# A change to a kernel

A Trainium2 kernel in raw Bass. Each change is traced through the code before it is run; then its result is given, and at the end why.

## The inputs

The reference program's inputs, by name, type and shape:

~~~text
L0_attn_x: float32 [4, 256, 256]
L0_attn_Wq: float32 [256, 256]
L0_attn_Wkv_down: float32 [64, 256]
L0_attn_Wk_up: float32 [256, 64]
L0_attn_Wv_up: float32 [256, 64]
L0_attn_Wo: float32 [256, 256]
L0_ffn_w_fc: float32 [1024, 256]
L0_ffn_w_proj: float32 [256, 1024]
~~~

## The kernel

This version passes the check below. Parts that the changes do not touch are left out, as marked.

~~~python
import concourse.bass as bass
from concourse import mybir
from contextlib import ExitStack
B, T, C, L, H, F = 4, 256, 256, 64, 16, 1024
HD = C // H
P = 128
WINDOW, SINK = 64, 4
TT_ = T // P
CC = C // P
FC = F // P
G = 4
NT = H // G
BLK = 64
VW = HD + 1
QB = 128.0
LN_EPS, FFN_EPS = 1e-5, 1e-6
BIAS_ROWS = BLK + 2 * H + SINK
# ... lines 18 to 21 left out
def layer_kernel(nc, x, wq, wkv, wku, wvu, wo, wfc, wproj, c_idf, c_idh, c_idb, c_mask0, c_mask1,
# ... lines 23 to 27 left out
    AX = mybir.AxisListType
    ctx = ExitStack()
    with ctx:
        def sb(name, shape, dt):
            return ctx.enter_context(nc.sbuf_tensor(name, shape, dt))
        def sem(name):
            return ctx.enter_context(nc.semaphore(name))
        idf = sb("idf", [P, P], fp32)
# ... lines 36 to 40 left out
        bias = sb("bias", [BIAS_ROWS, 2 * H + 1, P], bf16)
# ... lines 42 to 46 left out
        neghalf = sb("neghalf", [P, 5], fp32)
# ... lines 48 to 55 left out
        wkvT = sb("wkvT", [P, 2, CC, L], fp16)
# ... lines 57 to 70 left out
        sq = sb("sq", [P, 5], fp32)
        rsq = sb("rsq", [P, 5], fp32)
        root = sb("root", [P, 5], fp32)
        sc = sb("sc", [P, 5], fp32)
        rr = sb("rr", [P, 2], fp32)
        un = sb("un", [P, 2], fp32)
        xin = sb("xin", [P, TT_, C], fp32)
        st1 = sb("st1", [P, TT_, 6], fp32)
        mv1 = sb("mv1", [P, TT_, 2], fp32)
        ve1 = sb("ve1", [P, TT_], fp32)
        rs1 = sb("rs1", [P, TT_], fp32)
        xn = sb("xn", [P, TT_, C], fp32)
        st2 = sb("st2", [P, TT_, 6], fp32)
        mv2 = sb("mv2", [P, TT_, 2], fp32)
        ve2 = sb("ve2", [P, TT_], fp32)
        rs2 = sb("rs2", [P, TT_], fp32)
        cx = sb("cx", [P, TT_, C], fp32)
        gx = sb("gx", [P, TT_], fp32)
        gxr = sb("gxr", [P, TT_], fp32)
        ga1 = sb("ga1", [P, TT_], fp32)
        a1 = sb("a1", [P, TT_], fp32)
        txs = sb("txs", [P, TT_, C], fp32)
        xhT = sb("xhT", [P, CC, T], fp16)
        xlT = sb("xlT", [P, CC, T], fp16)
        thT = sb("thT", [P, CC, T], fp16)
        tlT = sb("tlT", [P, CC, T], fp16)
# ... lines 97 to 115 left out
        E32 = sb("E32", [P, 2, 2, 2 * T], fp32)
        EH = sb("EH", [P, G, NT, T], fp16)
        EL = sb("EL", [P, G, NT, T], fp16)
        ES32 = sb("ES32", [H * SINK, T], fp32)
        ESH = sb("ESH", [H * SINK, T], fp16)
        ESL = sb("ESL", [H * SINK, T], fp16)
        rden = sb("rden", [P, TT_, H], fp32)
# ... lines 123 to 128 left out
        gl = sb("gl", [P, TT_, F], fp32)
# ... lines 130 to 133 left out
        nmh = sb("nmh", [P, TT_], fp32)
        ch = sb("ch", [P, TT_, F], fp32)
# ... lines 136 to 142 left out
        ring = [ctx.enter_context(nc.psum_tensor(f"ring{i}", [P, 2, 512], fp32)) for i in range(3)]
        aux = ctx.enter_context(nc.psum_tensor("aux", [P, 512], fp32))
        acc = ctx.enter_context(nc.psum_tensor("acc", [P, 512], fp32))
# ... lines 146 to 152 left out
        ld_x = stage("ld_x", 16); ld_res = stage("ld_res", 16); st_out = primed_stage("st_out", 16)
# ... lines 154 to 159 left out
        pool_pro = sem("pool_pro")
        tr_x = stage("tr_x", 1); mm_lat = stage("mm_lat", 1); mm_q = stage("mm_q", 1)
        mm_k = stage("mm_k", 1); mm_v = stage("mm_v", 1); mm_vs = stage("mm_vs", 1)
        xh_ok = stage("xh_ok", 1); xl_ok = stage("xl_ok", 1); th_ok = stage("th_ok", 1); tl_ok = stage("tl_ok", 1)
# ... lines 164 to 166 left out
        var1 = stage("var1", TT_); rstd1 = stage("rstd1", 1); xn_ok = stage("xn_ok", TT_)
        gx_ok = stage("gx_ok", TT_); tx_ok = stage("tx_ok", TT_); a1_ok = stage("a1_ok", 1)
        pool_f = stage("pool_f", 4)
        s1 = stage("s1", 6); s1s = stage("s1s", 1); red1 = primed_stage("red1", 6); red1s = stage("red1s", 1)
        m_ok = stage("m_ok", 2); mT = primed_stage("mT", 1); mT_ok = stage("mT_ok", 1)
        s2 = stage("s2", 4); s2s = primed_stage("s2s", 1); ex = primed_stage("ex", 4); exh = stage("exh", 4); el_ok = primed_stage("el_ok", 4); exs = stage("exs", 2); els = stage("els", 1)
        pv = primed_stage("pv", TT_); y_ok = stage("y_ok", TT_); tr_y = primed_stage("tr_y", 1)
# ... lines 174 to 178 left out
        DF, DB = 9, 11
        dve_f = stage("dve_f", DF); dve_b = stage("dve_b", DB)
        def wait(eng, st, b, k=None):
            s, per, start = st
            v = b * per + (per if k is None else k) + start
            if not isinstance(v, int) or v > start:
                eng.wait_ge(s, v)
        def wait_before(eng, st, b):
            wait(eng, st, b, 0)
        def wait_apart(eng, st, b, k=None):
            wait(eng, st, b, k)
            if not isinstance(b, int):
                eng.sem_inc(passed, 1)
        x_v = x.rearrange("b (i p) c -> b p i c", p=P)
        out_v = out.rearrange("b (i p) c -> b p i c", p=P)
# ... lines 194 to 201 stand in the diff
        NU = len(USES)
        assert NU % 3 == 0
        AT = {(n, i): u for u, (n, i, _) in enumerate(USES)}
        def take(eng, name, i, b, back, front):
            u = AT[(name, i)]
            v, cur = u, True
            while True:
# ... lines 209 to 221 left out
                for st, k in USES[v][2]:
                    if cur:
                        wait(eng, st, b + 1 if is_front else b, k)
                    elif is_front:
                        wait(eng, st, b, k)
                    else:
                        wait_before(eng, st, b)
# ... lines 229 to 238 stand in the diff
            sp.dma_start(idf[:], c_idf).then_inc(ld_id, 16)
            sp.dma_start(xin[:], x_v[0]).then_inc(ld_x[0], 16)
            sp.dma_start(wfc_r[:], wfc.rearrange("(c p) k -> p c k", p=P)).then_inc(ld_wf, 16)
            sp.dma_start(wpr_r[:], wproj.rearrange("(c p) k -> p c k", p=P)).then_inc(ld_wp, 16)
            for dst, src in ((rowlo, c_rowlo), (gmask, c_gmask), (vsmask, c_vsmask), (idh, c_idh), (VSH, c_vsones),
                             (idb, c_idb), (mask0, c_mask0), (mask1, c_mask1), (msink, c_msink), (mov, c_mov),
# ... lines 245 to 254 stand in the diff
                    wait(sp, o_ok, b)
                    sp.dma_start(out_v[b], ob[:]).then_inc(st_out[0], 16)
            schedule(sp, body)
            wait(sp, st_out, B - 1)
        @block.gpsimd
        def _(pool):
            for n, (dst, v) in enumerate(((neghalf, -0.5), (wsq, 0.0), (ones, 1.0), (BDH, 0.0), (BDL, 0.0),
                                          (VH, 1.0), (VL, 0.0), (VSL, 0.0))):
                nc.gpsimd.memset(dst[:], v).then_inc(memsets, 1)
# ... lines 264 to 273 stand in the diff
                wait(pool, exh, b, r + 1)
                if r == 0:
                    wait_before(pool, pv, b)
# ... lines 277 to 310 stand in the diff
                        wait(pool, pool_b, b, 3 * i + 1)
                        nc.gpsimd.tensor_tensor(rsh[:, i:i + 1], veh[:, i:i + 1], neghalf[:, 0:1], ALU.pow).then_inc(pool_b[0], 1)
                        wait(pool, pool_b, b, 3 * i + 2)
                        nc.gpsimd.tensor_tensor(ga2[:, i:i + 1], rsh[:, i:i + 1], gh[:, i:i + 1], ALU.mult).then_inc(pool_b[0], 1)
                        if i == 0:
# ... lines 316 to 321 stand in the diff
            for n, (dst, src) in enumerate(((wq_r[:], wq.rearrange("(c p) k -> p c k", p=P)), (wkv_r[:], wkv),
                                            (wku_r[:], wku.rearrange("(c p) k -> p c k", p=P)),
                                            (wvu_r[:], wvu.rearrange("(c p) k -> p c k", p=P)),
                                            (wo_r[:], wo.rearrange("(c p) k -> p c k", p=P)))):
                act.dma_start(dst, src).then_inc(ld_w[n], 16)
            for n, w in enumerate((wq_r, wkv_r, wku_r, wvu_r, wo_r)):
# ... lines 328 to 330 left out
                rows = w.shape[0]
# ... lines 332 to 335 left out
            for c in range(CC):
                nc.scalar.activation(wqT[:, 0, c, :, :, :], ring[0][:, c, 0:C].rearrange("p (h e) -> p h e", h=H).unsqueeze(2).to_broadcast([P, H, 2, HD]),
                                     ACT.Copy, scale=sc[:, 0:1]).then_inc(w_ev, 1)
            act.wait_ge(w_tr, 2)
            nc.scalar.activation(wkvT[:, 0], ring[1][:, 0, 0:CC * L].rearrange("p (c l) -> p c l", c=CC), ACT.Copy, scale=sc[:, 1:2]).then_inc(w_ev, 1)
            nc.scalar.activation(wkT[:, 0], ring[1][0:L, 1, 0:C].rearrange("p (h e) -> p h e", h=H).unsqueeze(2).to_broadcast([L, H, 2, HD]),
                                 ACT.Copy, scale=sc[0:L, 2:3]).then_inc(w_ev, 1)
# ... lines 343 to 350 stand in the diff
                        if i == 0:
                            wait(act, a1_ok, b)
# ... lines 353 to 377 stand in the diff
                    if back:
                        wait(act, mm_q, b)
                    nc.scalar.activation(xhT[:], src[:, 0, :].rearrange("p (c t) -> p c t", c=CC), ACT.Copy).then_inc(xh_ok[0], 1)
                    if back:
                        wait(act, fc, b)
# ... lines 383 to 394 stand in the diff
                    nc.scalar.activation(qh[:], ring[AT[("f_q", 0)] % 3][:].rearrange("p a n -> p (a n)"), ACT.Copy).then_inc(qh_ok[0], 1)
                    wait(act, mm_k, f)
                    if back:
                        wait(act, s2s, b)
                    nc.scalar.activation(KH[:].rearrange("p t n -> p (t n)"), ring[AT[("f_k", 0)] % 3][:].rearrange("p a n -> p (a n)"),
                                         ACT.Copy, scale=KV_SCALE).then_inc(kh_ok[0], 1)
# ... lines 401 to 405 left out
                    slot = ring[AT[("f_v", 0)] % 3]
# ... lines 407 to 431 left out
        def _(dve):
# ... lines 433 to 440 left out
            def scale_factors():
                dve.wait_ge(w_sqtot, 1)
                nc.vector.tensor_scalar(sq[:], acc[:, 0:10].rearrange("p (a c) -> p a c", a=5)[:, :, 0], LEAST, None, ALU.max).then_inc(bounds, 1)
                dve.wait_ge(roots, 1)
                nc.vector.tensor_scalar(sc[:], rsq[:], NORM, None, ALU.mult).then_inc(scales, 1)
                did_pro(nc.vector.tensor_scalar(rr[:, 0:1], root[:, 0:1], root[:, 2:3], 1.0 / (NORM ** 2 * HD ** 0.5), ALU.mult, ALU.mult))
                did_pro(nc.vector.tensor_scalar(rr[:, 1:2], root[:, 4:5], root[:, 3:4], NORM ** -2, ALU.mult, ALU.mult))
                settle_pro()
                nc.vector.tensor_scalar(un[:], rr[:], root[:, 1:2], 1.0 / (NORM * KV_SCALE), ALU.mult, ALU.mult).then_inc(undo, 1)
            def weight_low_halves():
                def low(ev, k, lo, src, hi):
                    dve.wait_ge(w_ev, ev)
                    nc.vector.scalar_tensor_tensor(out=lo, in0=src, scalar=sc[0:src.shape[0], k:k + 1], in1=hi,
                                                   op0=ALU.mult, op1=ALU.subtract).then_inc(w_lo, 1)
                for c in range(CC):
                    for d in range(2):
                        low(1 + c, 0, wqT[:, 1, c, :, d, :], ring[0][:, c, 0:C].rearrange("p (h e) -> p h e", h=H), wqT[:, 0, c, :, d, :])
                low(3, 1, wkvT[:, 1], ring[1][:, 0, 0:CC * L].rearrange("p (c l) -> p c l", c=CC), wkvT[:, 0])
                for d in range(2):
                    low(5, 2, wkT[:, 1, :, d, :], ring[1][0:L, 1, 0:C].rearrange("p (h e) -> p h e", h=H), wkT[:, 0, :, d, :])
                low(5, 3, wvT[:, 1], ring[1][0:L, 1, C:2 * C], wvT[:, 0])
                low(6, 4, woT[:, 1], ring[2][:, :, 0:C], woT[:, 0])
            def weight_sums():
                dve.wait_ge(ld_wf, 16)
                nc.vector.tensor_reduce(out=wsum[:, 0, :], in_=wfc_r[:], axis=AX.X, op=ALU.add,
                                        apply_absolute_value=True).then_inc(w_abs, 1)
# ... lines 467 to 476 left out
            def ternary(n):
# ... lines 478 to 480 left out
                nc.vector.scalar_tensor_tensor(out=tern[:, n], in0=w, scalar=thr[:, n:n + 1], in1=neg_t[:, n],
                                               op0=ALU.is_gt, op1=ALU.subtract).then_inc(w_tern, 1)
            def second_transposed():
# ... lines 484 to 497 stand in the diff
                        src = ring[AT[("p1", r)] % 3]
                        if r < 2:
                            nc.vector.tensor_reduce(out=mx[:, 0, 8 * r:8 * r + 8], in_=src[:].rearrange("p a (t k) -> p (a t) k", t=NT),
                                                    axis=AX.X, op=ALU.max).then_inc(red1[0], 1)
                        else:
                            gp, tp = divmod(r - 2, 2)
                            o = mx[:, 1, :].rearrange("p (g t) -> p g t", g=G)[:, 2 * gp:2 * gp + 2, 2 * tp:2 * tp + 2]
                            nc.vector.tensor_reduce(out=o, in_=src[:, :, 0:2 * (T - BLK)].rearrange("p a (t k) -> p a t k", t=2),
                                                    axis=AX.X, op=ALU.max).then_inc(red1[0], 1)
                    wait(dve, s1s, b)
                    nc.vector.tensor_reduce(out=flat(smx), in_=aux[:, 0:TT_ * H * SINK].rearrange("p (h s) -> p h s", s=SINK),
                                            axis=AX.X, op=ALU.max).then_inc(red1s[0], 1)
# ... lines 510 to 512 left out
                    settle("b")
                    wait_before(dve, mT, b)
                    nc.vector.tensor_scalar(mhl[:, :, 0, :], mm[:], -1.0, None, ALU.mult).then_inc(m_ok[0], 1)
                    wait(dve, m_ok, b, 1)
                    nc.vector.scalar_tensor_tensor(out=mhl[:, :, 1, :], in0=mm[:], scalar=-1.0, in1=mhl[:, :, 0, :],
                                                   op0=ALU.mult, op1=ALU.subtract).then_inc(m_ok[0], 1)
# ... lines 519 to 563 stand in the diff
                        for j in range(2):
                            did(nc.vector.bn_stats(sth[:, i, j, :], gl[:, i, 512 * j:512 * j + 512]), "b")
                        settle("b", wait_apart)
# ... lines 567 to 572 stand in the diff
                            wait_before(dve, a2_ok, b)
                        nc.vector.tensor_reduce(out=gh[:, i:i + 1], in_=ch[:, i, :], axis=AX.X, op=ALU.max,
                                                apply_absolute_value=True).then_inc(gh_ok[0], 1)
                        wait(dve, gh_ok, b, i + 1)
                        did(nc.vector.reciprocal(ghr[:, i:i + 1], gh[:, i:i + 1]), "b")
# ... lines 578 to 603 stand in the diff
                        ternary(0)
                    wait(dve, qh_ok, f)
# ... lines 606 to 612 left out
                    nc.vector.scalar_tensor_tensor(out=flat(KL), in0=ring[AT[("f_k", 0)] % 3][:].rearrange("p a n -> p (a n)"), scalar=KV_SCALE,
                                                   in1=flat(KH), op0=ALU.mult, op1=ALU.subtract).then_inc(kl_ok[0], 1)
                    wait(dve, kl_ok, f)
                    for d, s in ((BDH, KH), (BDL, KL)):
                        o = flat(d).rearrange("p (t n) -> p t n", t=NT)
# ... lines 618 to 623 stand in the diff
                                                   op0=ALU.mult, op1=ALU.subtract).then_inc(v_ok[0], 1)
                    wait(dve, mm_vs, f)
                    nc.vector.scalar_tensor_tensor(out=vs32[:], in0=aux[0:H * SINK, 0:C].rearrange("p (h d) -> p h d", h=H), scalar=KV_SCALE,
                                                   in1=vsmask[:].unsqueeze(2).to_broadcast([H * SINK, H, HD]), op0=ALU.mult, op1=ALU.mult).then_inc(vs_ok[0], 1)
                    wait(dve, vs_ok, f, 1)
                    nc.vector.tensor_copy(VSH[:, :, 0:HD], vs32[:]).then_inc(vs_ok[0], 1)
                    wait(dve, vs_ok, f, 2)
                    nc.vector.tensor_tensor(VSL[:, :, 0:HD], vs32[:], VSH[:, :, 0:HD], ALU.subtract).then_inc(vs_ok[0], 1)
# ... lines 632 to 637 stand in the diff
                        nc.vector.tensor_tensor(t2l[:, i].rearrange("p k n -> p (k n)"), ring[AT[("t2T", i)] % 3][:].rearrange("p a n -> p (a n)"),
                                                t2h[:, i].rearrange("p k n -> p (k n)"), ALU.subtract).then_inc(t2l_ok[0], 1)
                    wait(dve, yh_ok, b)
                    wait_before(dve, mm_wo, b)
                    nc.vector.tensor_tensor(ylT[:], aux[:].rearrange("p (c t) -> p c t", c=CC), yhT[:], ALU.subtract).then_inc(yl_ok[0], 1)
                    wait(dve, mm_wo, b)
                    wait(dve, ld_res, b)
                    for i in range(TT_):
                        nc.vector.scalar_tensor_tensor(out=xat[:, i, :], in0=aux[:, i * C:(i + 1) * C], scalar=un[:, 1:2],
                                                       in1=xres[:, i, :], op0=ALU.mult, op1=ALU.add).then_inc(xa_ok[0], 1)
                    wait(dve, xa_ok, b)
                    wait_before(dve, st_out, b)
                    for i in range(TT_):
                        wait(dve, pr, b, i + 1)
# ... lines 652 to 658 stand in the diff
        def _(pe):
            def flat(t):
# ... lines 661 to 682 left out
            N_EV, N_LO = 6, 9
            HALVES = ((0, 0), (0, 1), (1, 0))
            def weight_totals():
                pe.wait_ge(w_abs, 1 + FC)
                pe.wait_ge(bounds, 1)
                nc.tensor.matmul(acc[:, 0:2 * FC], ones[:], flat(wsum), start=True, stop=True).then_inc(w_tot, 1)
            def weights():
# ... lines 690 to 700 left out
                for j, slot in enumerate((acc, aux)):
                    for k in range(4):
                        for c in range(CC):
                            last = nc.tensor.transpose(slot[:].bitcast(fp16)[:, k * C + c * P:k * C + (c + 1) * P],
                                                       tern[:, 1, c * F + (4 * j + k) * P:c * F + (4 * j + k + 1) * P], idh[:])
# ... lines 706 to 712 stand in the diff
                def fc_tile(i):
                    if i == 0:
                        wait(pe, th_ok, b); wait(pe, tl_ok, b)
                    s = slot("fc", i)
                    for n in range(2):
                        for m, (c, src) in enumerate([(c, src) for src in (thT, tlT) for c in range(CC)]):
# ... lines 719 to 724 stand in the diff
                        s = slot("p1", r)
                        q0, k0, heads, mask = (0, 0, range(NT), mask0) if r < 2 else (P, BLK, range(2 * (r % 2), 2 * (r % 2) + 2), mask1)
                        n, gp = mask.shape[1], (r if r < 2 else (r - 2) // 2)
                        for a in range(2):
                            nc.tensor.matmul(s[:, a, 0:n * len(heads)].rearrange("p (t k) -> p t k", t=len(heads)), idb[:],
                                             mask[:].unsqueeze(1).to_broadcast([P, len(heads), n]), start=True, stop=False, skip_group_check=True)
# ... lines 731 to 752 left out
                    for r in range(4):
                        gp, tp = divmod(r, 2)
# ... lines 755 to 762 left out
                        for j in range(2):
                            t = 2 * tp + j
                            for q0, n, k0 in ((0, P, 0), (P, BLK, BLK), (P + BLK, BLK, P)):
                                for K in (KH, KL):
                                    for a in range(2):
                                        g = 32 * (2 * gp + a)
# ... lines 769 to 793 stand in the diff
                        for n, (x_half, w_half) in enumerate(HALVES):
                            for c in range(CC):
                                last = nc.tensor.matmul(s[:, t // 2, (t % 2) * T:(t % 2 + 1) * T],
                                                        wqT[:, w_half, c, G * t:G * t + G].rearrange("p h d e -> p (h d e)"), (xhT, xlT)[x_half][:, c, :],
                                                        start=(n == 0 and c == 0), stop=(n == 2 and c == CC - 1), skip_group_check=True)
# ... lines 799 to 816 stand in the diff
                    wait(pe, els, b)
# ... lines 818 to 825 stand in the diff
                                             start=(n == 0), stop=False, skip_group_check=True)
                        for h in range(H):
                            t, g = divmod(h, G)
                            parts = ((0, P, 0, 0),) if i == 0 else ((0, BLK, P, 1), (BLK, BLK, P + BLK, 2))
                            for p0, m, q0, v in parts:
                                for e, w in ((EH, VH), (EH, VL), (EL, VH)):
# ... lines 832 to 840 left out
                if front:
# ... lines 842 to 853 left out
                    for j in range(3):
                        for n, (l_half, w_half) in enumerate(HALVES):
                            last = nc.tensor.matmul(s[:, j // 2, (j % 2) * C:(j % 2 + 1) * C], (latH, latL)[l_half][:, BLK * j:BLK * j + P],
                                                    wvT[:, w_half], start=(n == 0), stop=(n == 2), skip_group_check=True)
                    last.then_inc(mm_v[0], 1)
                    for n, (l_half, w_half) in enumerate(HALVES):
# ... lines 860 to 866 stand in the diff
                        wait(pe, t2, b, i + 1)
                        s = slot("t2T", i)
                        for k in range(FC):
                            last = nc.tensor.transpose(s[:, k // 4, (k % 4) * P:(k % 4 + 1) * P], t2s[:, i, k * P:(k + 1) * P], idf[:])
                        last.then_inc(tr_h[0], 1)
                    wait(pe, y_ok, b)
# ... lines 873 to 895 left out
def shape_constants():
# ... lines 897 to 910 left out
    bias = np.zeros((BIAS_ROWS, 2 * H + 1, P), np.float32)
# ... lines 912 to 950 left out
~~~

## The check

Each version is built for the chip and then run in the instruction-level simulator with its race detector on. The run must end, and the outputs must be finite and agree with the reference within bounds. A version can fail by a data race, a semaphore race, a deadlock, NaN or inf, wrong values, a read of memory that it has not written, or a refusal by the build. The simulator fills memory that was never written with NaN and refuses most reads of bytes that still belong to an earlier tile.

## Change 1, to the kernel above

~~~diff
--- before.py
+++ after.py
@@ -194,8 +194,10 @@
         USES = (
             [("p1", r, [(red1, r + 1)]) for r in range(6)]
             + [("fc", i, [(gelu, i + 1)]) for i in range(TT_)]
-            + [("p2", r, [(exh, r + 1)]) for r in range(4)]
-            + [("f_tr", 0, [(xl_ok, 1), (tl_ok, 1)]), ("f_q", 0, [(q_ok, 1)]),
+            + [("p2", r, [(exh, r + 1)]) for r in range(2)]
+            + [("f_tr", 0, [(xl_ok, 1), (tl_ok, 1)])]
+            + [("p2", r, [(exh, r + 1)]) for r in range(2, 4)]
+            + [("f_q", 0, [(q_ok, 1)]),
                ("f_k", 0, [(kl_ok, 1)]), ("f_v", 0, [(v_ok, 1)])]
             + [("t2T", i, [(t2l_ok, i + 1)]) for i in range(TT_)]
         )
@@ -229,10 +231,12 @@
                 break
             return ring[u % 3]
         def schedule(eng, body):
-            body(-1, False, True)
-            with eng.Fori(0, B - 1) as b:
-                body(b, True, True)
-            body(B - 1, True, False)
+            body(-2, False, False, True)
+            body(-1, False, True, True)
+            with eng.Fori(0, B - 2) as b:
+                body(b, True, True, True)
+            body(B - 2, True, True, False)
+            body(B - 1, True, False, False)
         block = ctx.enter_context(nc.Block())
         @block.sync
         def _(sp):
@@ -245,10 +249,10 @@
                              (bias, c_bias)):
                 view = dst[:].bitcast(mybir.dt.uint16) if dst.dtype == bf16 else dst[:]
                 sp.dma_start(view, src).then_inc(ld_const, 16)
-            def body(b, back, front):
-                if front and back:
-                    wait(sp, xn_ok, b)
-                    sp.dma_start(xin[:], x_v[b + 1]).then_inc(ld_x[0], 16)
+            def body(b, back, front, rows):
+                if front and rows:
+                    wait(sp, xn_ok, b + 1)
+                    sp.dma_start(xin[:], x_v[b + 2]).then_inc(ld_x[0], 16)
                 if back:
                     wait_before(sp, xa_ok, b)
                     sp.dma_start(xres[:], x_v[b]).then_inc(ld_res[0], 16)
@@ -264,10 +268,11 @@
             pool.wait_ge(memsets, N_SET)
             for s in primed:
                 pool.sem_inc(s, 1)
-            pool.wait_ge(bounds, 1)
-            nc.gpsimd.tensor_tensor(rsq[:], sq[:], neghalf[:], ALU.pow).then_inc(pool_pro, 1)
-            pool.wait_ge(pool_pro, 1)
-            nc.gpsimd.tensor_tensor(root[:], sq[:], rsq[:], ALU.mult).then_inc(roots, 1)
+            def norms():
+                pool.wait_ge(bounds, 1)
+                nc.gpsimd.tensor_tensor(rsq[:], sq[:], neghalf[:], ALU.pow).then_inc(pool_pro, 1)
+                pool.wait_ge(pool_pro, 1)
+                nc.gpsimd.tensor_tensor(root[:], sq[:], rsq[:], ALU.mult).then_inc(roots, 1)
             def low_half(b, r):
                 gp, tp = divmod(r, 2)
                 wait(pool, ex, b, r + 1)
@@ -277,34 +282,20 @@
                 at = (slice(None), slice(2 * gp, 2 * gp + 2), slice(2 * tp, 2 * tp + 2))
                 nc.gpsimd.tensor_tensor(EL[at].rearrange("p g t q -> p g (t q)"), E32[:, r % 2],
                                         EH[at].rearrange("p g t q -> p g (t q)"), ALU.subtract).then_inc(el_ok[0], 1)
-            def body(b, back, front):
+            def body(b, back, front, rows):
+                if back:
+                    for r in range(4):
+                        low_half(b, r)
+                    wait(pool, exs, b)
+                    nc.gpsimd.tensor_tensor(ESL[:], ES32[:], ESH[:], ALU.subtract).then_inc(els[0], 1)
                 if front:
-                    f = b + 1
-                    wait_apart(pool, var1, f)
-                    nc.gpsimd.tensor_scalar(ve1[:], mv1[:, :, 1], LN_EPS, None, ALU.add).then_inc(pool_f[0], 1)
-                    wait(pool, pool_f, f, 1)
-                    nc.gpsimd.tensor_tensor(rs1[:], ve1[:], neghalf[:, 0:TT_], ALU.pow).then_inc(rstd1[0], 1)
-                if back:
-                    low_half(b, 0)
-                    low_half(b, 1)
-                if front:
-                    wait_apart(pool, gx_ok, f)
-                    nc.gpsimd.tensor_scalar(ve2[:], mv2[:, :, 1], FFN_EPS, None, ALU.add).then_inc(pool_f[0], 1)
-                    wait(pool, pool_f, f, 2)
-                    nc.gpsimd.tensor_tensor(rs2[:], ve2[:], neghalf[:, 0:TT_], ALU.pow).then_inc(pool_f[0], 1)
-                    wait(pool, pool_f, f, 3)
-                    nc.gpsimd.tensor_tensor(ga1[:], rs2[:], gx[:], ALU.mult).then_inc(pool_f[0], 1)
                     if back:
                         wait(pool, gelu, b)
                     else:
                         pool.wait_ge(means, 1)
-                    wait_apart(pool, pool_f, f, 4)
+                    wait_apart(pool, pool_f, b + 1, 4)
                     nc.gpsimd.tensor_scalar(a1[:], ga1[:], gam128[:, 0:1], None, ALU.mult).then_inc(a1_ok[0], 1)
                 if back:
-                    low_half(b, 2)
-                    low_half(b, 3)
-                    wait(pool, exs, b)
-                    nc.gpsimd.tensor_tensor(ESL[:], ES32[:], ESH[:], ALU.subtract).then_inc(els[0], 1)
                     for i in range(TT_):
                         wait_apart(pool, gh_ok, b, i + 1)
                         nc.gpsimd.tensor_scalar(veh[:, i:i + 1], mvh[:, i, 1:2], FFN_EPS, None, ALU.add).then_inc(pool_b[0], 1)
@@ -316,6 +307,22 @@
                             wait_before(pool, o_ok, b)
                         wait_apart(pool, pool_b, b, 3 * i + 3)
                         nc.gpsimd.tensor_scalar(a2[:, i:i + 1], ga2[:, i:i + 1], gam128[:, 1:2], None, ALU.mult).then_inc(a2_ok[0], 1)
+                if rows:
+                    n = b + 2
+                    wait_apart(pool, var1, n)
+                    nc.gpsimd.tensor_scalar(ve1[:], mv1[:, :, 1], LN_EPS, None, ALU.add).then_inc(pool_f[0], 1)
+                    wait(pool, pool_f, n, 1)
+                    nc.gpsimd.tensor_tensor(rs1[:], ve1[:], neghalf[:, 0:TT_], ALU.pow).then_inc(rstd1[0], 1)
+                    wait_apart(pool, gx_ok, n)
+                    nc.gpsimd.tensor_scalar(ve2[:], mv2[:, :, 1], FFN_EPS, None, ALU.add).then_inc(pool_f[0], 1)
+                    wait(pool, pool_f, n, 2)
+                    nc.gpsimd.tensor_tensor(rs2[:], ve2[:], neghalf[:, 0:TT_], ALU.pow).then_inc(pool_f[0], 1)
+                    wait(pool, pool_f, n, 3)
+                    if front:
+                        wait(pool, a1_ok, n - 1)
+                    nc.gpsimd.tensor_tensor(ga1[:], rs2[:], gx[:], ALU.mult).then_inc(pool_f[0], 1)
+                if not (back or front):
+                    norms()
             schedule(pool, body)
         @block.scalar
         def _(act):
@@ -343,8 +350,20 @@
             nc.scalar.activation(wvT[:, 0], ring[1][0:L, 1, C:2 * C], ACT.Copy, scale=sc[0:L, 3:4]).then_inc(w_ev, 1)
             act.wait_ge(w_tr, 3)
             nc.scalar.activation(woT[:, 0], ring[2][:, :, 0:C], ACT.Copy, scale=sc[:, 4:5]).then_inc(w_ev, 1)
-            def body(b, back, front):
+            def body(b, back, front, rows):
                 f = b + 1
+                def exponentials(r):
+                    gp, tp = divmod(r, 2)
+                    at = (slice(None), slice(2 * gp, 2 * gp + 2), slice(2 * tp, 2 * tp + 2))
+                    src = ring[AT[("p2", r)] % 3]
+                    wait(act, s2, b, r + 1)
+                    if r < 2:
+                        wait_before(act, pv, b)
+                        wait_before(act, el_ok, b)
+                    else:
+                        wait(act, el_ok, b, r - 1)
+                    nc.scalar.activation(E32[:, r % 2], src[:], ACT.Exp, scale=un[:, 0:1]).then_inc(ex[0], 1)
+                    nc.scalar.activation(EH[at].rearrange("p g t q -> p g (t q)"), src[:], ACT.Exp, scale=un[:, 0:1]).then_inc(exh[0], 1)
                 if back:
                     for i in range(TT_):
                         wait(act, fc, b, i + 1)
@@ -353,25 +372,8 @@
                             wait_before(act, t2, b)
                         nc.scalar.activation(gl[:, i, :], ring[AT[("fc", i)] % 3][:].rearrange("p a n -> p (a n)"),
                                              ACT.Gelu, scale=a1[:, i:i + 1]).then_inc(gelu[0], 1)
-                    for r in range(4):
-                        gp, tp = divmod(r, 2)
-                        wait(act, s2, b, r + 1)
-                        if r == 0:
-                            wait_before(act, pv, b)
-                        at = (slice(None), slice(2 * gp, 2 * gp + 2), slice(2 * tp, 2 * tp + 2))
-                        src = ring[AT[("p2", r)] % 3]
-                        if r < 2:
-                            wait_before(act, el_ok, b)
-                        else:
-                            wait(act, el_ok, b, r - 1)
-                        nc.scalar.activation(E32[:, r % 2], src[:], ACT.Exp, scale=un[:, 0:1]).then_inc(ex[0], 1)
-                        nc.scalar.activation(EH[at].rearrange("p g t q -> p g (t q)"), src[:], ACT.Exp, scale=un[:, 0:1]).then_inc(exh[0], 1)
-                    wait(act, s2s, b)
-                    for e in (ES32, ESH):
-                        nc.scalar.activation(e[:], aux[0:H * SINK, 0:T], ACT.Exp, scale=un[0:H * SINK, 0:1]).then_inc(exs[0], 1)
-                    for i in range(TT_):
-                        wait(act, nm_ok, b, i + 1)
-                        nc.scalar.activation(ch[:, i, :], gl[:, i, :], ACT.Identity, bias=nmh[:, i:i + 1]).then_inc(ch_ok[0], 1)
+                    exponentials(0)
+                    exponentials(1)
                 if front:
                     wait(act, tr_x, f)
                     src = ring[AT[("f_tr", 0)] % 3]
@@ -383,12 +385,24 @@
                     nc.scalar.activation(thT[:], src[:, 1, :].rearrange("p (c t) -> p c t", c=CC), ACT.Copy).then_inc(th_ok[0], 1)
                     if not back:
                         weights()
+                if back:
+                    for i in range(TT_):
+                        wait(act, nm_ok, b, i + 1)
+                        nc.scalar.activation(ch[:, i, :], gl[:, i, :], ACT.Identity, bias=nmh[:, i:i + 1]).then_inc(ch_ok[0], 1)
+                    exponentials(2)
+                if front:
                     wait(act, mm_lat, f)
                     if back:
                         wait(act, mm_vs, b)
                     nc.scalar.activation(latH[:], aux[0:L, 0:T], ACT.Copy).then_inc(lath_ok[0], 1)
                     nc.scalar.activation(latSH[:], aux[0:L, 0:SINK].unsqueeze(1).to_broadcast([L, H, SINK]),
                                          ACT.Copy).then_inc(lath_ok[0], 1)
+                if back:
+                    exponentials(3)
+                    wait(act, s2s, b)
+                    for e in (ES32, ESH):
+                        nc.scalar.activation(e[:], aux[0:H * SINK, 0:T], ACT.Exp, scale=un[0:H * SINK, 0:1]).then_inc(exs[0], 1)
+                if front:
                     wait(act, mm_q, f)
                     if back:
                         wait(act, q_ok, b)
@@ -484,14 +498,51 @@
                 for j, slot in enumerate((acc, aux)):
                     dve.wait_ge(w_tr, 6 + j)
                     nc.vector.tensor_copy(prT[:, 4 * j:4 * j + 4, :], slot[:].bitcast(fp16).rearrange("p (k c) -> p k c", k=4)).then_inc(w_ev, 1)
-            def body(b, back, front):
+            def body(b, back, front, rows):
                 f = b + 1
                 steps = {"f": 0, "b": 0}
                 def did(ins, w):
                     steps[w] += 1
                     ins.then_inc((dve_f if w == "f" else dve_b)[0], 1)
                 def settle(w, how=wait):
-                    how(dve, dve_f if w == "f" else dve_b, f if w == "f" else b, steps[w])
+                    how(dve, dve_f if w == "f" else dve_b, b + 2 if w == "f" else b, steps[w])
+                n = b + 2
+                def row_stats():
+                    wait(dve, ld_x, n)
+                    for i in range(TT_):
+                        did(nc.vector.bn_stats(st1[:, i, :], xin[:, i, :]), "f")
+                    settle("f", wait_apart)
+                    for i in range(TT_):
+                        nc.vector.bn_aggr(mv1[:, i, :], st1[:, i, :]).then_inc(var1[0], 1)
+                def row_norm():
+                    wait(dve, rstd1, n)
+                    wait(dve, var1, n)
+                    if front:
+                        wait(dve, tr_x, b + 1)
+                    for i in range(TT_):
+                        nc.vector.tensor_scalar(xn[:, i, :], xin[:, i, :], mv1[:, i, 0:1], rs1[:, i:i + 1],
+                                                ALU.subtract, ALU.mult).then_inc(xn_ok[0], 1)
+                    wait(dve, xn_ok, n)
+                    for i in range(TT_):
+                        did(nc.vector.bn_stats(st2[:, i, :], xn[:, i, :]), "f")
+                    settle("f", wait_apart)
+                    for i in range(TT_):
+                        did(nc.vector.bn_aggr(mv2[:, i, :], st2[:, i, :]), "f")
+                    settle("f")
+                def row_scale():
+                    for i in range(TT_):
+                        did(nc.vector.tensor_scalar(cx[:, i, :], xn[:, i, :], mv2[:, i, 0:1], None, ALU.subtract), "f")
+                    settle("f")
+                    if front:
+                        wait(dve, pool_f, b + 1)
+                    for i in range(TT_):
+                        nc.vector.tensor_reduce(out=gx[:, i:i + 1], in_=cx[:, i, :], axis=AX.X, op=ALU.max,
+                                                apply_absolute_value=True).then_inc(gx_ok[0], 1)
+                    wait(dve, gx_ok, n)
+                    did(nc.vector.reciprocal(gxr[:], gx[:]), "f")
+                    settle("f")
+                    for i in range(TT_):
+                        nc.vector.tensor_scalar(txs[:, i, :], cx[:, i, :], gxr[:, i:i + 1], QB, ALU.mult, ALU.mult).then_inc(tx_ok[0], 1)
                 if back:
                     for r in range(6):
                         wait(dve, s1, b, r + 1)
@@ -519,45 +570,13 @@
                     wait(dve, mT, b)
                     wait_before(dve, s2s, b)
                     nc.vector.tensor_copy(mov[BLK:BLK + 2 * H, :], aux[BLK:BLK + 2 * H, 0:T // 2].bitcast(bf16)).then_inc(mT_ok[0], 1)
-                if front:
-                    if not back:
-                        scale_factors()
-                    wait(dve, ld_x, f)
-                    for i in range(TT_):
-                        did(nc.vector.bn_stats(st1[:, i, :], xin[:, i, :]), "f")
-                    settle("f", wait_apart)
-                    for i in range(TT_):
-                        nc.vector.bn_aggr(mv1[:, i, :], st1[:, i, :]).then_inc(var1[0], 1)
-                    wait(dve, rstd1, f)
-                    wait(dve, var1, f)
-                    if back:
-                        wait(dve, tr_x, b)
-                    for i in range(TT_):
-                        nc.vector.tensor_scalar(xn[:, i, :], xin[:, i, :], mv1[:, i, 0:1], rs1[:, i:i + 1],
-                                                ALU.subtract, ALU.mult).then_inc(xn_ok[0], 1)
-                    wait(dve, xn_ok, f)
-                    for i in range(TT_):
-                        did(nc.vector.bn_stats(st2[:, i, :], xn[:, i, :]), "f")
-                    settle("f", wait_apart)
-                    for i in range(TT_):
-                        did(nc.vector.bn_aggr(mv2[:, i, :], st2[:, i, :]), "f")
-                    settle("f")
-                    for i in range(TT_):
-                        did(nc.vector.tensor_scalar(cx[:, i, :], xn[:, i, :], mv2[:, i, 0:1], None, ALU.subtract), "f")
-                    settle("f")
-                    if back:
-                        wait(dve, a1_ok, b)
-                    for i in range(TT_):
-                        nc.vector.tensor_reduce(out=gx[:, i:i + 1], in_=cx[:, i, :], axis=AX.X, op=ALU.max,
-                                                apply_absolute_value=True).then_inc(gx_ok[0], 1)
-                    wait(dve, gx_ok, f)
-                    did(nc.vector.reciprocal(gxr[:], gx[:]), "f")
-                    settle("f")
-                    for i in range(TT_):
-                        nc.vector.tensor_scalar(txs[:, i, :], cx[:, i, :], gxr[:, i:i + 1], QB, ALU.mult, ALU.mult).then_inc(tx_ok[0], 1)
-                    if not back:
-                        weight_low_halves()
-                        weight_sums()
+                if not back and not front:
+                    row_stats()
+                    row_norm()
+                    row_scale()
+                    scale_factors()
+                    weight_low_halves()
+                    weight_sums()
                 if back:
                     for i in range(TT_):
                         wait(dve, gelu, b, i + 1)
@@ -567,6 +586,14 @@
                         did(nc.vector.bn_aggr(mvh[:, i, :], flat(sth[:, i])), "b")
                         settle("b")
                         nc.vector.tensor_scalar(nmh[:, i:i + 1], mvh[:, i, 0:1], -1.0, None, ALU.mult).then_inc(nm_ok[0], 1)
+                if front:
+                    wait(dve, tr_x, f)
+                    src = ring[AT[("f_tr", 0)] % 3]
+                    wait(dve, xh_ok, f)
+                    nc.vector.tensor_tensor(xlT[:], src[:, 0, :].rearrange("p (c t) -> p c t", c=CC), xhT[:], ALU.subtract).then_inc(xl_ok[0], 1)
+                    wait(dve, th_ok, f)
+                    nc.vector.tensor_tensor(tlT[:], src[:, 1, :].rearrange("p (c t) -> p c t", c=CC), thT[:], ALU.subtract).then_inc(tl_ok[0], 1)
+                if back:
                     for i in range(TT_):
                         wait(dve, ch_ok, b, i + 1)
                         if i == 0:
@@ -578,26 +605,10 @@
                         settle("b")
                         nc.vector.tensor_scalar(t2s[:, i, :], ch[:, i, :], ghr[:, i:i + 1], QB, ALU.mult, ALU.mult).then_inc(t2[0], 1)
                 if front:
-                    wait(dve, tr_x, f)
-                    src = ring[AT[("f_tr", 0)] % 3]
-                    wait(dve, xh_ok, f)
-                    nc.vector.tensor_tensor(xlT[:], src[:, 0, :].rearrange("p (c t) -> p c t", c=CC), xhT[:], ALU.subtract).then_inc(xl_ok[0], 1)
-                    wait(dve, th_ok, f)
-                    nc.vector.tensor_tensor(tlT[:], src[:, 1, :].rearrange("p (c t) -> p c t", c=CC), thT[:], ALU.subtract).then_inc(tl_ok[0], 1)
                     wait(dve, mm_lat, f)
                     wait(dve, lath_ok, f)
                     nc.vector.tensor_tensor(latL[:], aux[0:L, 0:T], latH[:], ALU.subtract).then_inc(latl_ok[0], 1)
                     nc.vector.tensor_tensor(latSL[:], aux[0:L, 0:SINK].unsqueeze(1).to_broadcast([L, H, SINK]), latSH[:], ALU.subtract).then_inc(latl_ok[0], 1)
-                if back:
-                    for i in range(TT_):
-                        wait(dve, pv, b, i + 1)
-                        o = (acc if i == 0 else aux)[:, 0:H * VW].rearrange("p (h d) -> p h d", h=H)
-                        did(nc.vector.reciprocal(rden[:, i, :], o[:, :, HD]), "b")
-                        settle("b")
-                        if i == 0:
-                            wait_before(dve, tr_y, b)
-                        nc.vector.tensor_tensor(y[:, i, :].rearrange("p (h d) -> p h d", h=H), o[:, :, 0:HD],
-                                                rden[:, i, :].unsqueeze(2).to_broadcast([P, H, HD]), ALU.mult).then_inc(y_ok[0], 1)
                 if front:
                     if not back:
                         weights()
@@ -618,6 +629,21 @@
                         o = bass.AP(o.tensor, o.offset, [o.ap[0], [P + SINK, NT], [NT * SINK, G], [1, SINK]])
                         nc.vector.tensor_tensor(o, s[:, :, 0:SINK].unsqueeze(2).to_broadcast([P, NT, G, SINK]),
                                                 gmask[:].unsqueeze(1).unsqueeze(3).to_broadcast([P, NT, G, SINK]), ALU.mult).then_inc(bd_ok[0], 1)
+                if rows and back:
+                    row_stats()
+                if back:
+                    for i in range(TT_):
+                        wait(dve, pv, b, i + 1)
+                        o = (acc if i == 0 else aux)[:, 0:H * VW].rearrange("p (h d) -> p h d", h=H)
+                        did(nc.vector.reciprocal(rden[:, i, :], o[:, :, HD]), "b")
+                        settle("b")
+                        if i == 0:
+                            wait_before(dve, tr_y, b)
+                        nc.vector.tensor_tensor(y[:, i, :].rearrange("p (h d) -> p h d", h=H), o[:, :, 0:HD],
+                                                rden[:, i, :].unsqueeze(2).to_broadcast([P, H, HD]), ALU.mult).then_inc(y_ok[0], 1)
+                if rows and back:
+                    row_norm()
+                if front:
                     wait(dve, vh_ok, f)
                     nc.vector.scalar_tensor_tensor(out=VL[:, :, :, 0:HD], in0=ring[AT[("f_v", 0)] % 3][:].rearrange("p a n -> p (a n)")[:, 0:3 * C]
                                                    .rearrange("p (j h d) -> p j h d", j=3, h=H), scalar=KV_SCALE, in1=VH[:, :, :, 0:HD],
@@ -632,6 +658,11 @@
                     if not back:
                         ternary(1)
                         second_transposed()
+                        row_stats()
+                        row_norm()
+                        row_scale()
+                if rows and back:
+                    row_scale()
                 if back:
                     for i in range(TT_):
                         wait(dve, t2h_ok, b, i + 1)
@@ -652,7 +683,7 @@
                         wait(dve, a2_ok, b, i + 1)
                         nc.vector.scalar_tensor_tensor(out=ob[:, i, :], in0=acc[:, i * C:(i + 1) * C], scalar=a2[:, i:i + 1],
                                                        in1=xat[:, i, :], op0=ALU.mult, op1=ALU.add).then_inc(o_ok[0], 1)
-                assert not front or steps["f"] == DF, steps
+                assert not rows or steps["f"] == DF, steps
                 assert not back or steps["b"] == DB, steps
             schedule(dve, body)
         @block.tensor
@@ -706,7 +737,7 @@
                     last.then_inc(w_tr, 1)
                 pe.wait_ge(w_ev, N_EV + 4)
                 pe.wait_ge(ld_const, N_CONST)
-            def body(b, back, front):
+            def body(b, back, front, rows):
                 f = b + 1
                 def slot(name, i=0):
                     return take(pe, name, i, b, back, front)
@@ -719,6 +750,31 @@
                             last = nc.tensor.matmul(s[:, n, :], src[:, c, i * P:(i + 1) * P], fcT[:, c, 512 * n:512 * n + 512],
                                                     start=(m == 0), stop=(m == 2 * CC - 1))
                     last.then_inc(fc[0], 1)
+                def transposed_rows():
+                    s = slot("f_tr")
+                    if not back:
+                        pe.wait_ge(w_lo, N_LO)
+                    wait(pe, xn_ok, f)
+                    for c in range(CC):
+                        for i in range(TT_):
+                            nc.tensor.transpose(s[:, 0, c * T + i * P:c * T + (i + 1) * P], xn[:, i, c * P:(c + 1) * P], idf[:])
+                    wait(pe, tx_ok, f)
+                    for c in range(CC):
+                        for i in range(TT_):
+                            last = nc.tensor.transpose(s[:, 1, c * T + i * P:c * T + (i + 1) * P], txs[:, i, c * P:(c + 1) * P], idf[:])
+                    last.then_inc(tr_x[0], 1)
+                def latents():
+                    wait(pe, xh_ok, f)
+                    wait(pe, xl_ok, f)
+                    if back:
+                        wait(pe, mT_ok, b)
+                    for n, (x_half, w_half) in enumerate(HALVES):
+                        for c in range(CC):
+                            last = nc.tensor.matmul(aux[0:L, 0:T], wkvT[:, w_half, c, :], (xhT, xlT)[x_half][:, c, :],
+                                                    start=(n == 0 and c == 0), stop=(n == 2 and c == CC - 1))
+                    last.then_inc(mm_lat[0], 1)
+                    if not back:
+                        weight_totals()
                 if back:
                     wait(pe, q_ok, b); wait(pe, kh_ok, b)
                     for r in range(6):
@@ -769,25 +825,18 @@
                                         last = nc.tensor.matmul(s[:, a, T * j + q0:T * j + q0 + n], K[g:g + 32, t, k0:k0 + P],
                                                                 Q[g:g + 32, t, q0:q0 + n], start=False, stop=True, skip_group_check=True)
                         last.then_inc(s2[0], 1)
+                        if front and r == 1:
+                            transposed_rows()
+                        if front and r == 2:
+                            latents()
+                    if front:
+                        wait(pe, latl_ok, f)
                     nc.tensor.matmul(aux[:, 0:T], bias[:, 2 * H, :], mov[:], start=True, stop=False, skip_group_check=True)
                     for t in range(NT):
                         for K in (BDH, BDL):
                             last = nc.tensor.matmul(aux[:, 0:T], K[:, t, :], Q[:, t, :], start=False,
                                                     stop=(t == NT - 1 and K is BDL), skip_group_check=True)
                     last.then_inc(s2s[0], 1)
-                if front:
-                    s = slot("f_tr")
-                    if not back:
-                        pe.wait_ge(w_lo, N_LO)
-                    wait(pe, xn_ok, f)
-                    for c in range(CC):
-                        for i in range(TT_):
-                            nc.tensor.transpose(s[:, 0, c * T + i * P:c * T + (i + 1) * P], xn[:, i, c * P:(c + 1) * P], idf[:])
-                    wait(pe, tx_ok, f)
-                    for c in range(CC):
-                        for i in range(TT_):
-                            last = nc.tensor.transpose(s[:, 1, c * T + i * P:c * T + (i + 1) * P], txs[:, i, c * P:(c + 1) * P], idf[:])
-                    last.then_inc(tr_x[0], 1)
                 def q_products():
                     s = slot("f_q")
                     for t in range(NT):
@@ -799,18 +848,9 @@
                                 if (t, n, c) != (NT - 1, 2, CC - 1):
                                     yield
                     last.then_inc(mm_q[0], 1)
-                if front:
-                    wait(pe, xh_ok, f)
-                    wait(pe, xl_ok, f)
-                    if back:
-                        wait(pe, exs, b)
-                    for n, (x_half, w_half) in enumerate(HALVES):
-                        for c in range(CC):
-                            last = nc.tensor.matmul(aux[0:L, 0:T], wkvT[:, w_half, c, :], (xhT, xlT)[x_half][:, c, :],
-                                                    start=(n == 0 and c == 0), stop=(n == 2 and c == CC - 1))
-                    last.then_inc(mm_lat[0], 1)
-                    if not back:
-                        weight_totals()
+                if front and not back:
+                    transposed_rows()
+                    latents()
                 q_steps = q_products() if front else iter(())
                 if back:
                     wait(pe, exs, b)
@@ -818,8 +858,6 @@
                     wait(pe, exh, b)
                     wait(pe, el_ok, b)
                     wait_before(pe, o_ok, b)
-                    if front:
-                        wait(pe, latl_ok, f)
                     for i, o in ((0, acc), (1, aux)):
                         for n, (e, v) in enumerate(((ESH, VSH), (ESH, VSL), (ESL, VSH))):
                             nc.tensor.matmul(o[:, 0:H * VW], e[:, i * P:(i + 1) * P], v[:].rearrange("p h d -> p (h d)"),
@@ -860,7 +898,7 @@
                         last = nc.tensor.matmul(aux[0:H * SINK, 0:C], (latSH, latSL)[l_half][:].rearrange("p h s -> p (h s)"), wvT[:, w_half],
                                                 start=(n == 0), stop=(n == 2))
                     last.then_inc(mm_vs[0], 1)
-                if not back:
+                if front and not back:
                     weights()
                 if back:
                     for i in range(TT_):
~~~

### Trace

1. Hunks in order.
   - USES: `f_tr` moves between `p2` 1 and 2.
   - `schedule`: new body(-2), plus a third flag `rows`.
   - SP: `xin` loads x_v[b + 2].
   - Pool: `norms()` is wrapped. The low halves come first, then a1, the b work and the rows of n = b + 2.
   - ACT: `exponentials(r)` is split around xhT/thT, ch and latH.
   - DVE: `row_stats`, `row_norm` and `row_scale` for n; xlT/tlT go earlier, and pv/y moves behind the K work.
   - PE: `transposed_rows` after p2 1, `latents` after p2 2, both before the sink product in aux. The exs wait becomes mT_ok, and the latl_ok wait moves.

2. Trip counts, B = 4. Bodies are b = -2, -1, 0, 1, 2, 3. `rows` gives n = 0, 1, 2, 3; `front` gives f = 0..3; `back` gives b = 0..3. SP loads x_v[1] at b = -1, x_v[2] at 0 and x_v[3] at 1, and x_v[0] comes from the prologue. All four batches are covered.

3. Ring indices: p1 0-5, fc 6-7, p2 8, 9, f_tr 10, p2 11, 12, f_q 13, f_k 14, f_v 15, t2T 16, 17. NU = 18, divisible by 3. PE issues p2 0, p2 1, f_tr, p2 2, p2 3, which is this order. Predecessors by slot: f_tr follows fc 1 (gelu 2); p2 2 follows p2 0 (exh 1); p2 3 follows p2 1 (exh 2); f_q follows f_tr (xl_ok, tl_ok); f_k follows p2 2 (exh 3); f_v follows p2 3 (exh 4). In body 3 the front uses are absent, so t2T 1 goes back to p2 2, whose exh 3 releases it. The walk inside `take` is partly left out, but its printed cases fit these indices.

4. Do the counts still match? DVE f steps: 2 (st1) + 2 (st2) + 2 (mv2) + 2 (cx) + 1 (gxr) = 9 = DF, and `settle` now uses b + 2 as base. Pool: ve1, ve2, rs2, ga1 = 4 on pool_f. Batch 0 runs on base 0 in body(-2), batch 1 on base 9 in body(-1). Agreement.

5. Can xin be overwritten early? SP waits `xn_ok, b + 1`; the DVE statistics on xin were settled before xn was written. At b = 0 the wait is for 2 · 2 = 4, and then x_v[2] lands. The DVE waits `ld_x, n`. Closed.

6. The row buffers now run one batch ahead.
   - xn for n is written after `wait(dve, tr_x, b + 1)`, so PE has finished with batch n - 1 of both xn and txs. PE had also waited tx_ok, which covers cx.
   - gx for n waits `pool_f, b + 1`, all four, so ga1 n - 1 has read it.
   - mv2 for n follows rstd1 n, which Pool issues only after its own wait for pool_f count 2 of n - 1; ve2 had then read mv2.
   - ga1 for n follows `a1_ok, n - 1`. rs2 for n follows the pool_f 4 wait in front of a1.
   - a1 for f waits gelu b.
   Each reader stands before its overwriter.

7. Prologue. In body(-2) the DVE does rows 0 with Pool and then `scale_factors`; Pool reaches `norms()` after ga1 0. The DVE raises bounds, Pool raises roots, the DVE raises scales, ACT converts the weights, and the DVE takes the low halves. Does Pool block first? It waits var1 0 and gx_ok 0, both ahead of scale_factors on the DVE. `means` is waited only in body(-1), where the DVE does not need Pool until row_norm 1. PE in body(-2) issues nothing. No cycle.

8. xhT and thT move up. ACT waits mm_q b for xhT and fc b for thT. The DVE writes xlT after xh_ok and tlT after th_ok, so those waits carry over. ACT reads `src[:, 1, :]` while the DVE reads `src[:, 0, :]`. Each half is 512 fp32 = 2048 bytes, one bank, and the Trainium skill on PSUM allows different banks at once.

9. aux, the most shared bank. Order in body b: sink maxima, mT, latents, sink scores, pv 1, mm_vs, tr_y, mm_wo. Latents wait `mT_ok, b`, raised after the DVE copies aux into mov. ACT reads aux for latH/latSH; the DVE waits lath_ok, reads aux and raises latl_ok. PE waits `latl_ok, f` before the bias product into aux, which covers both readers. ACT reads the sink scores, and PE waits exs before pv. Dropping the old latl_ok wait in front of pv is covered by the earlier one. latH is written after mm_vs b. No two engines are left together on the bank by these lines.

10. E32, EH and ESH. For r < 2 ACT waits the previous pv and all previous el_ok; for r = 2, 3 it waits el_ok r - 1. Pool takes the halves in order 0..3, so E32[:, 0] is read before r = 2 writes it. ESH follows exponentials(0), hence the previous pv.

11. Waits in body 0 for a cycle. ACT: gelu, exp 0, 1; xhT needs tr_x 1, whose rows came in body(-1). ch needs nm_ok, which the DVE raises before it waits tr_x. exp 2 needs s2 3, so exh 1: done. latH needs mm_lat, so xl_ok, which the DVE raises before ch_ok. exp 3 needs s2 4, so exh 2. Sink exps need s2s, so latl_ok, which the DVE raises after t2s. t2s needs only ch_ok, since its ghr is the DVE's own. Pool's a1 and a2 sit behind exs, and DVE row_norm, the first to need Pool, sits after pv. The chain runs out.

12. The DVE now does Q, K and BD before pv. Did the old pv wait guard Q's overwrite? qh_ok comes from mm_q, on PE after the s2s matmuls; the TensorE page of the Trainium skill has matmuls complete in program order, so Q's readers are done. KH waits s2s by name. VL and VSH remain behind pv.

13. Can the new DVE order block PE? mm_vs overwrites aux after pv 1, so PE needs y_ok before it. The lines from the V loop to mm_vs show no wait; it must stand in the left-out K/V lines. If it stood before mm_k, the DVE would wait kh_ok before raising y_ok: a cycle. Before the V products it is harmless, because y comes before `wait(dve, vh_ok, f)`. The deciding lines are left out. Placing y exactly between K and V fits the harmless position.

14. Once-only work in body(-1): ACT and DVE `weights()` and `ternary` sit under front and not back, and PE has `if front and not back: weights()`. Each runs once. With rows False in body 2, pool_f and dve_f are not advanced and nobody waits for n = 4.

15. Weighing: no printed line gives a fault. The riskiest new access is the latent product into aux ahead of the sink scores; it is closed by `wait(pe, mT_ok, b)` before and `wait(pe, latl_ok, f)` after. The residue is the unseen y_ok position, which would mean a deadlock. Forecast: the run ends with matching outputs.

Verdict before the run: it passes the check (chance of passing: 77 in 100).

### Result

The version passed the check.

## Why change 1 passed

A near version deadlocked:

~~~text
DeadlockException: Deadlock detected!
simulate(): machine quiescent with 33 timeline(s) still parked — deadlock:
  core 0 I-118: parked on SemWait { wait: SyncWait { sync_type: semaphore, id: 149, ant_name: Some("var1"), wait_mode: sem_ge_imm, wait_value: Some(2), wait_reg: None }, receive_overhead_ns: 35 }
  core 0 I-283: parked on SemWait { wait: SyncWait { sync_type: semaphore, id: 121, ant_name: Some("scales"), wait_mode: sem_ge_imm, wait_value: Some(1), wait_reg: None }, receive_overhead_ns: 8 }
[cut]
~~~

From that version to this one:

~~~diff
--- before.py
+++ after.py
@@ -234,5 +234,5 @@
             body(-2, False, False, True)
             body(-1, False, True, True)
-            with eng.Fori(0, B - 3) as b:
+            with eng.Fori(0, B - 2) as b:
                 body(b, True, True, True)
             body(B - 2, True, True, False)
@@ -572,8 +572,8 @@
                     nc.vector.tensor_copy(mov[BLK:BLK + 2 * H, :], aux[BLK:BLK + 2 * H, 0:T // 2].bitcast(bf16)).then_inc(mT_ok[0], 1)
                 if not back and not front:
-                    scale_factors()
                     row_stats()
                     row_norm()
                     row_scale()
+                    scale_factors()
                     weight_low_halves()
                     weight_sums()
@@ -899,5 +899,5 @@
                                                 start=(n == 0), stop=(n == 2))
                     last.then_inc(mm_vs[0], 1)
-                if not back:
+                if front and not back:
                     weights()
                 if back:
~~~

The easiest place to break was the new prologue body(-2). There, Pool waits `wait_apart(pool, var1, n)` and `wait_apart(pool, gx_ok, n)`, and only afterwards calls `norms()`, which raises roots. On the DVE, `scale_factors()` contains `dve.wait_ge(roots, 1)`. The passing order puts `row_stats()`, `row_norm()` and `row_scale()` first, so var1 and gx_ok arrive, Pool reaches `norms()`, and roots, then scales, follow.

The near version called `scale_factors()` before `row_stats()`. The DVE then waits for roots, Pool waits for var1 to reach 2, and only the DVE's later bn_aggr instructions raise var1. The message shows a park on var1 >= 2 (likely Pool's I-118) and one on scales >= 1 (likely ACT's I-283, since ACT scales the weights by sc). The DVE's own park is not in the printed lines; the wait on roots is read from the code. The rule comes from the code: each engine meets its waits in its own order.

Two other lines differ. `Fori(0, B - 3)` would omit b = 1, and an unguarded PE `weights()` would be issued in body(-2) as well as body(-1). No run of either alone is shown, and neither is needed for this cycle.

In the steady bodies, aux is kept apart by `wait(pe, mT_ok, b)` before the latents and `wait(pe, latl_ok, f)` before the sink scores.

On a chip. No chip run of this version is shown, and a pass in the simulator leaves that open.

The trace in hindsight. The forecast was right. Step 7 decided it: Pool's waits on var1 and gx_ok for batch 0 are both met ahead of `scale_factors`, which is the order the near version broke. Steps 2 and 14 cover the two other differing lines: the loop trips b = 0 and 1, and the single PE `weights()`. Step 13 rested on left-out lines for where PE waits y_ok, and step 3 partly on the unseen part of `take`. The result settles the doubt about a deadlock in the simulator; the exact place of the y_ok wait stays unseen.

To carry over. When prologue work moves behind new waits on one engine, as `norms()` did behind var1 and gx_ok, check that the partner engine raises those semaphores before it waits for the moved work's result.
